# A change to a kernel

A Trainium2 kernel in raw Bass. Each change is traced through the code before it is run; then its result is given, and at the end why.

## The inputs

From the reference program:

~~~python
kernel_name = 'mk_adaln_d1_jaxref_r4_516c7d'
~~~

The reference program's inputs, by name, type and shape:

~~~text
L0_attn_x: float32 [2, 1024, 512]
L0_attn_W_K: float32 [16, 128, 512]
L0_attn_W_Q: float32 [16, 128, 512]
L0_attn_W_V: float32 [16, 128, 512]
L0_attn_W_O: float32 [512, 2048]
L0_ffn_Wg: float32 [512, 8]
L0_ffn_bg: float32 [8]
L0_ffn_Wgate: float32 [6, 512, 256]
L0_ffn_bgate: float32 [6, 256]
L0_ffn_Wup: float32 [6, 512, 256]
L0_ffn_bup: float32 [6, 256]
L0_ffn_Wdown: float32 [6, 256, 512]
L0_ffn_bdown: float32 [6, 512]
L0_ffn_Ws_up: float32 [512, 512]
L0_ffn_bs_up: float32 [512]
L0_ffn_Ws_down: float32 [512, 512]
L0_ffn_bs_down: float32 [512]
L0_c: float32 [2, 512]
L0_wmod: float32 [512, 3072]
~~~

## The kernel

This version passes the check below. Parts that the changes do not touch are left out, as marked.

~~~python
from contextlib import ExitStack
import concourse.bass as bass
from concourse import mybir
F32 = mybir.dt.float32
F32R = mybir.dt.float32r
ACT = mybir.ActivationFunctionType
ALU = mybir.AluOpType
AX = mybir.AxisListType
P = 128
EPS = 1e-5
MASKED = -1e10
def block_kernel(nc, x_in, w_attn, w_mod, c_T, w_router, b_router, w_routed, w_shared_up, w_shared_down,
                 b_shared_up, b_down, out):
    B, S, D = x_in.shape
    H = w_attn.shape[0]
    DC = D // P
    QT = S // P
    NT = B * QT
    W = 512
    NG = S // W
    TG = B * NG
    TPG = W // P
    E = b_router.shape[0]
    NR = w_routed.shape[0]
    NSH = w_shared_down.shape[0]
    NM = NSH + NR
    HC = w_shared_down.shape[2] // D
    HID = HC * P
    SCALE = float(P) ** -0.5
    TOPK = NR
    y_dram = nc.dram_tensor("y_scratch", (B, S, D), F32, kind="Internal").ap()
    x2_dram = nc.dram_tensor("x2_scratch", (B, S, D), F32, kind="Internal").ap()
    def tiles(dram, group):
        b, g = divmod(group, NG)
        return dram[b, g * W:(g + 1) * W, :].rearrange("(t p) d -> p t d", p=P)
# ... lines 36 to 38 left out
    with ExitStack() as ctx:
        def sb(name, shape, dt, c=ctx):
            return c.enter_context(nc.sbuf_tensor(name, shape, dt))
        def sem(name):
            return ctx.enter_context(nc.semaphore(name))
        ident = sb("ident", [P, P], F32)
# ... lines 45 to 50 left out
        sc = sb("sc", [P, DC, B], F32)
        sc_wide = sb("sc_wide", [P, DC * B, P], F32)
        NLN = 2 * TG
        st = sb("st", [P, NLN, TPG, 6], F32)
# ... lines 55 to 125 stand in the diff
        mix = sb("mix", [P, NT, 1 + NR], F32)
        rank = sb("rank", [P, NT, E], F32)
        gs = sb("gs", [P, NT, E], F32)
# ... lines 129 to 134 left out
        ps_s = [ps(f"ps_s{k}", [P, 2, W]) for k in range(2)]
        ps_t = [ps(f"ps_t{k}", [P, W]) for k in range(2)]
# ... lines 137 to 143 stand in the diff
        P_BANK = [0, 1, 0, 1, 0, 1, 0, 1, 1, 0, 0, 1]
        def score_pieces(i):
            return (1, P * (i + 1)) if P * (i + 1) <= W else (2, P * (i + 1) // 2)
# ... lines 147 to 150 left out
        ps_gu = [[ps_s[c][:, k, :] for k in range(2)] for c in range(2)]
        ps_d = [ps_t[0], ps_t[1], ps_g[0], ps_g[1]]
# ... lines 153 to 156 left out
        wmod_loaded = [sem(f"wmod_loaded{v}") for v in range(6)]
# ... lines 158 to 164 left out
        x_loaded = [sem(f"x_loaded{g}") for g in range(NG)]
# ... lines 166 to 169 left out
        ln_rstd = sem("ln_rstd")
        xn_ready = sem("xn_ready")
# ... lines 172 to 177 stand in the diff
        wqkv_rounded = sem("wqkv_rounded")
        wqkv_split = sem("wqkv_split")
        wo_rounded = sem("wo_rounded")
        wo_split = sem("wo_split")
        proj_done = sem("proj_done")
        qk_hi_done = sem("qk_hi_done")
        qk_lo_done = sem("qk_lo_done")
        vT_copied = sem("vT_copied")
        vtr_done = sem("vtr_done")
# ... lines 187 to 195 left out
        pv_done = sem("pv_done")
# ... lines 197 to 199 left out
        wo_done = sem("wo_done")
        acc_done = sem("acc_done")
# ... lines 202 to 209 stand in the diff
        wr_rounded = sem("wr_rounded")
        wr_split = sem("wr_split")
# ... lines 212 to 216 left out
        bd_step = sem("bd_step")
# ... lines 218 to 226 left out
        mixT_done = sem("mixT_done")
        mixT_read = sem("mixT_read")
        bias_done = sem("bias_done")
        bias_added = sem("bias_added")
# ... lines 231 to 237 left out
        F_added = sem("F_added")
# ... lines 239 to 242 left out
        UNITS = H
        ATT = B * UNITS
        @block.sync
        def _(sp):
            sp.dma_start(cT[:, :, :], c_T).then_inc(cT_loaded, 16)
            mod_v = w_mod.rearrange("(k p) n -> p k n", p=P)
            def load_mod(v, dst):
                sp.dma_start(dst, mod_v[:, :, v * D:(v + 1) * D]).then_inc(wmod_loaded[v], 16)
            def load_x(b):
                for g in range(NG):
                    sp.dma_start(x_sb[:, g], tiles(x_in, NG * b + g)).then_inc(x_loaded[g], 16)
# ... lines 254 to 260 left out
            def stream(U, head_qkv, head_wo, par):
                if head_qkv is not None:
                    sp.wait_ge(wqkv_split, 3 * U + 6)
                    load_qkv(head_qkv, 1 - par)
# ... lines 265 to 273 stand in the diff
            load_mod(2, wmod[:, 2])
            sp.wait_ge(wqkv_split, 3)
            load_qkv(2, 0)
            for b in range(B):
# ... lines 278 to 281 left out
                more = b + 1 < B
                stream(u0 + UNITS - 4, UNITS - 1, UNITS - 2, 0)
                stream(u0 + UNITS - 3, 0 if more else None, UNITS - 1, 1)
                if more:
                    stream(u0 + UNITS - 2, 1, 0, 0)
                    sp.wait_ge(score_done, QT * (u0 + UNITS - 1))
                    load_x(b + 1)
# ... lines 289 to 306 stand in the diff
            load_shared(0)
# ... lines 308 to 324 stand in the diff
            sp.wait_ge(gd_split, NSH)
# ... lines 326 to 345 left out
        def _(pool):
# ... lines 347 to 359 left out
            nc.gpsimd.affine_select(out=rest_rows[:, :], in_=rest_rows[:, :], compare_op=ALU.is_ge, fill=0.0,
                                    base=-NB, pattern=[[-1, 1]], channel_multiplier=1).then_inc(const_done, 1)
            pool.wait_ge(const_done, 4)
            nc.gpsimd.affine_select(out=rest_rows[:, :], in_=rest_rows[:, :], compare_op=ALU.is_ge, fill=0.0,
                                    base=2 * NB - 1, pattern=[[-1, 1]], channel_multiplier=-1) \
# ... lines 365 to 375 stand in the diff
                    nc.gpsimd.tensor_tensor(wqkv_lo[:, k], wqkv_raw[:, par, k], wqkv_hi[:, k].bitcast(F32),
                                            ALU.subtract).then_inc(wqkv_split, 1)
            def split_wo(unit, par, loads, first=False):
                pool.wait_ge(wo_loaded[par], 16 * loads)
# ... lines 380 to 385 left out
            half = UNITS // 2
            for b in range(B):
                u0 = b * UNITS
                if b == 0:
                    split_qkv(0, 0, 1, first=True)
# ... lines 391 to 397 stand in the diff
                    split_wo(u0 + 1 + 2 * it, 1, b * half + it + 1)
                    split_qkv(u0 + 3 + 2 * it, 1, b * half + it + 2)
                    split_wo(u0 + 2 + 2 * it, 0, b * half + it + 2)
# ... lines 401 to 407 stand in the diff
                                    ALU.subtract).then_inc(wr_split, 1)
            def split_slice(m, par):
                pool.wait_ge(wf_loaded, 32 * m + 32)
                hi, lo = w_gd[par]
                round_to(hi[:, :, :], wf_raw[:, 0:2]).then_inc(gd_rounded, 1)
                pool.wait_ge(gd_rounded, m + 1)
                nc.gpsimd.tensor_tensor(lo[:, :, :], wf_raw[:, 0:2], hi[:, :, :].bitcast(F32), ALU.subtract) \
                  .then_inc(gd_split, 1)
            def split_up(n, par):
                hi, lo = w_up[par]
                round_to(hi[:, :, :], wf_raw[:, 2:3]).then_inc(up_rounded, 1)
                round_to(bgu[par][:, :, :], bgu_raw).then_inc(bgu_ready, 1)
                pool.wait_ge(up_rounded, n + 1)
# ... lines 421 to 428 stand in the diff
                for par in range(2):
                    m = 2 * it + par + NSH
                    pool.wait_ge(down_done, NT * (m - 1))
# ... lines 432 to 434 left out
        def _(act):
            nc_act = nc.scalar
            act.wait_ge(cT_loaded, 16)
            nc_act.activation(sc[:, :, :], cT[:, :, :], ACT.Exp, scale=-1.0).then_inc(silu_exp, 1)
            def layer_norm_sd(G):
                act.wait_ge(ln_var, G + 1)
                nc_act.activation(sd[:, G], sd[:, G], ACT.Sqrt).then_inc(ln_sd, 1)
            def layer_norm_out(G, dst_hi, col, banks, vec, b, chunks=range(DC)):
                for dc in chunks:
                    act.wait_ge(lnT_done, DC * G + dc + 1)
# ... lines 445 to 454 stand in the diff
                    dst = (q_hi, k_hi)[k // 2][par]
                    nc_act.activation(dst[:, g * W:(g + 1) * W], bank, ACT.Copy,
                                      scale=SCALE if k < 2 else 1.0).then_inc(qk_hi_done, 1)
                else:
                    nc_act.activation(vT[:, g, :], bank, ACT.Copy).then_inc(vT_copied, 1)
# ... lines 460 to 478 left out
            def slot(U, par, has_prev=True, has_next=True, also=lambda i: None):
# ... lines 480 to 504 left out
                if has_next:
# ... lines 506 to 511 stand in the diff
            def next_sd(b):
# ... lines 513 to 532 stand in the diff
                with act.Fori(0, UNITS // 2 - 1) as it:
# ... lines 534 to 546 left out
            def hidden_hi(step, tg, shared=False):
                for c in range(HC):
                    if shared:
                        act.wait_ge(silu_done, HC * step + c + 1)
                    else:
# ... lines 552 to 561 stand in the diff
                        normalise(tg + 1, range(DC // HC * c, DC // HC * (c + 1)))
                    silu(tg, c, lambda c: bsu[:, 0, c:c + 1], first=(tg == 0))
                hidden_hi(tg, tg, shared=True)
                if tg + 2 < TG:
                    layer_norm_sd(TG + tg + 2)
# ... lines 567 to 579 stand in the diff
                    n = 2 * it + par
# ... lines 581 to 586 left out
        def _(dve):
# ... lines 588 to 599 left out
            def layer_norm_stats(G, src):
                for t in range(TPG):
                    v.bn_stats(st[:, G, t], src[:, t]).then_inc(ln_stat, 1)
                for t in range(TPG):
                    dve.wait_ge(ln_stat, TPG * G + t + 1)
# ... lines 605 to 620 stand in the diff
                dve.wait_ge(mod_done, count)
                mod_ps = bank[:, 0:4 * DC * B].rearrange("p (v b) -> p v b", b=B)
                for vec in vecs:
                    rows = slice(vec * DC, (vec + 1) * DC)
                    last = v.tensor_scalar_add(mod_cols[:, rows], mod_ps[:, rows], float(vec % 2))
                last.then_inc(mod_read, 1)
            def gate_row(n, dst, bank, count):
# ... lines 628 to 630 left out
                v.tensor_scalar_add(dst, dst, -1.0).then_inc(gate_step, 1)
                dve.wait_ge(gate_step, 3 * n + 2)
                v.tensor_tensor(bank, bank, dst, ALU.mult).then_inc(gate_step, 1)
# ... lines 634 to 643 stand in the diff
                                       scalar=SCALE if k < 2 else 1.0, in1=hi[par][:, cols].bitcast(F32),
                                       op0=ALU.mult, op1=ALU.subtract).then_inc(qk_lo_done, 1)
            def v_rest(unit, par, g, bank):
# ... lines 647 to 650 left out
            def row_max(unit, i):
                pieces, n = score_pieces(i)
                bank = ps_s[i % 2]
                at = P * i - (pieces - 1) * n
# ... lines 655 to 679 left out
            def slot(U, par, has_prev=True, has_next=True, also=lambda i: None):
# ... lines 681 to 719 left out
                if has_next:
                    v_rest(U + 1, 1 - par, 1, ps_t[1])
                    row_max(U + 1, 0)
# ... lines 723 to 734 stand in the diff
                        if i in (1, 2):
# ... lines 736 to 749 stand in the diff
                if b == 0:
# ... lines 751 to 759 stand in the diff
                if b > 0:
                    last = QT * u0 - QT
# ... lines 762 to 769 stand in the diff
                    for n in range(B):
                        gate_row(n, ga_row[:, n], ps_g[n % 2][:, :], 2 + n)
# ... lines 772 to 777 left out
                slot(u0 + UNITS - 1, 1, has_next=False, also=ahead(b))
                if b + 1 < B:
                    layer_norm_rest(NG * (b + 1), hT_hi, hT_lo, 0, LN_BANKS[0])
# ... lines 781 to 792 stand in the diff
                    for c in range(HC):
                        dve.wait_ge(up_done, HC * step - HC * TG * NSH + c + 1)
                        dve.wait_ge(silu_done, HC * step + c + 1)
# ... lines 796 to 803 left out
            def add_down(m, tg, col=None):
                for k in range(TPG):
                    t = TPG * tg + k
                    dve.wait_ge(down_done, NT * m + t + 1)
                    if col is None:
                        if m == 0:
                            v.tensor_copy(F[:, t], ps_d[k][:, :]).then_inc(F_added, 1)
                        else:
                            dve.wait_ge(F_added, NT * (m - 1) + t + 1)
                            v.tensor_tensor(F[:, t], F[:, t], ps_d[k][:, :], ALU.add).then_inc(F_added, 1)
                    else:
                        dve.wait_ge(F_added, NT * m - NT + t + 1)
                        v.scalar_tensor_tensor(out=F[:, t], in0=ps_d[k][:, :],
# ... lines 817 to 823 stand in the diff
                v.scalar_tensor_tensor(out=bd_raw[:, :], in0=bd[:, :].bitcast(F32), scalar=rest_rows[0:3 * NB, :],
                                       in1=bd_raw[:, :], op0=ALU.mult, op1=ALU.add).then_inc(bd_step, 1)
                dve.wait_ge(bd_step, 2)
                v.tensor_copy(bd[:, :], bd_raw[:, :]).then_inc(bd_step, 1)
            def route():
# ... lines 829 to 863 left out
                v.tensor_tensor(mix[:, :, 1:1 + NR], rank[:, :, 0:NR], ginv[:, :, None].to_broadcast([P, NT, NR]),
                                ALU.mult).then_inc(mix_ready, 1)
                dve.wait_ge(mix_ready, 2)
                for part in range(2):
                    v.tensor_copy(mix3[:, :, part * NB:(part + 1) * NB], mix[:, :, :]).then_inc(mix3_step, 1)
# ... lines 869 to 908 stand in the diff
                    dve.wait_ge(F_added, NT * (NM - 1) + t + 1)
                    v.tensor_tensor(F[:, t], F[:, t], gb_row[:, tg // NG], ALU.mult).then_inc(F_scaled, 1)
# ... lines 911 to 913 left out
            def expert(n, m, par, last=False):
                for tg in range(TG):
# ... lines 916 to 918 left out
                    else:
# ... lines 920 to 925 stand in the diff
                    dve.wait_ge(bgu_ready, n + 1)
                    expert(n, NSH + n, par)
# ... lines 928 to 934 left out
        def _(pe):
            mm = nc.tensor.matmul
# ... lines 937 to 942 left out
            order = [0, 1, 3, 4]
            def mod_columns(n, w, bank):
                mod_ps = bank[:, 0:4 * DC * B].rearrange("p (v b) -> p v b", b=B)
                pe.wait_ge(wmod_loaded[order[n]], 16)
                for dc in range(DC):
                    for k in range(DC):
                        last = mm(mod_ps[:, n * DC + dc, :], w[:, k, dc * P:(dc + 1) * P],
                                  sc[:, k, :], start=(k == 0), stop=(k == DC - 1))
                return last
# ... lines 952 to 1029 left out
            def slot(U, par, has_prev=True, has_next=True, also=None):
# ... lines 1031 to 1150 left out
                p_transpose(U, 7, p_used)
                if has_next:
# ... lines 1153 to 1159 stand in the diff
                def used(dc):
                    if g == 0:
# ... lines 1162 to 1175 left out
            for b in range(B):
                u0 = b * UNITS
                if b == 0:
                    normalised_T(0, 0)
# ... lines 1180 to 1188 stand in the diff
                scores(u0, 0, 0)
                scores(u0, 0, 1)
# ... lines 1191 to 1214 left out
            def gate_chunk(step, par, tg, c, shared=False, first=False):
                for k in range(1 if shared else 2):
                    if not first:
                        pe.wait_ge((silu_done, hid_lo_done)[k], HC * step - HC + c + 1)
                    hi, lo = (w_gd, w_up)[k][par]
                    for dc in range(DC):
                        at = dc * HID + c * P
# ... lines 1222 to 1225 left out
            def gates_up(step, m, par, tg, shared=False):
                if tg == 0:
                    pe.wait_ge(gd_split, m + 1)
                    if not shared:
# ... lines 1230 to 1236 stand in the diff
                        pe.wait_ge(gateT_ready, tg + 2 if tg + 1 < TG else TG)
                    if isinstance(m, int) and m == 0 and tg == TG - 1 and k == 0:
                        pe.wait_ge(route_step, 1)
                    if isinstance(m, int) and m == 0 and tg == 0:
                        if k == 0:
                            pe.wait_ge(gateT_ready, 1)
                            pe.wait_ge(mod_read, 2 + 2 * B)
                    else:
                        pe.wait_ge(F_added, NT * m + TPG * (tg - 1) + k + 1)
# ... lines 1246 to 1252 stand in the diff
                    if tg == 0:
                        if dc == 0:
# ... lines 1255 to 1288 left out
            pe.wait_ge(F_added, NT - 2 * TPG + 1)
            gate_T = gateT[:, :, :].rearrange("e g w -> e (g w)")
            for t in range(NT):
# ... lines 1292 to 1320 stand in the diff
                    for tg in range(TG):
# ... lines 1322 to 1327 left out
def kernel(**inputs):
# ... lines 1329 to 1332 left out
    H, Dh, D = a["attn_W_Q"].shape
    DC = D // P
    NR, _, HID = a["ffn_Wgate"].shape
    HC = HID // P
    NSH = a["ffn_Ws_up"].shape[1] // HID
# ... lines 1338 to 1366 left out
~~~

## The check

Each version is built for the chip and then run in the instruction-level simulator with its race detector on. The run must end, and the outputs must be finite and agree with the reference within bounds. A version can fail by a data race, a semaphore race, a deadlock, NaN or inf, wrong values, a read of memory that it has not written, or a refusal by the build. The simulator fills memory that was never written with NaN and refuses most reads of bytes that still belong to an earlier tile. The race detector takes semaphore waits and drains, with what follows from them, as order. Queue order serves between TensorE's matmuls and transposes, except in the row-tile case below; on another engine it does not order a compute instruction's write after an earlier compute instruction's read, whatever the distance. It also counts as data races, when nothing orders them, two engines on one PSUM bank and 32-partition quadrant, reads included; two matmuls from different row tiles of one tiling mode into one bank and quadrant; and two Pool instructions in which different Q7 cores both read or both write the same 16 partitions, the cores being counted from each operand's start partition. A wait on an engine's compute instruction covers its earlier compute instructions. Most reads of SBUF or PSUM bytes last written under another tensor's name are refused, padding included.

## Change 1, to the kernel above

~~~diff
--- before.py
+++ after.py
@@ -55,71 +55,73 @@
         mv = sb("mv", [P, NLN, TPG, 2], F32)
         sd = sb("sd", [P, NLN, TPG], F32)
         rstd = sb("rstd", [P, NLN, TPG], F32)
+        w_gd = [None, None]
+        with ExitStack() as y:
+            acc = sb("acc", [P, QT, D], F32, y)
+        w_gd[1] = [sb(f"w_gd_{part}1", [P, 2, HC * D], F32R) for part in ("hi", "lo")]
         attn = ExitStack()
         hT_hi = sb("hT_hi", [P, DC, S], F32R, attn)
         hT_lo = sb("hT_lo", [P, DC, S], F32R, attn)
-        q_hi, q_lo, k_hi, k_lo = [], [], [], []
-        for par in range(2):
-            if par == 0:
-                with ExitStack() as ln:
-                    x_sb = sb("x_sb", [P, NG, TPG, D], F32, ln)
-            q_hi.append(sb(f"q_hi{par}", [P, S], F32R, attn))
-            q_lo.append(sb(f"q_lo{par}", [P, S], F32R, attn))
-            k_hi.append(sb(f"k_hi{par}", [P, S], F32R, attn))
-            k_lo.append(sb(f"k_lo{par}", [P, S], F32R, attn))
-        v_hi = [sb(f"v_hi{par}", [P, QT, P], F32R, attn) for par in range(2)]
-        v_lo = [sb(f"v_lo{par}", [P, QT, P], F32R, attn) for par in range(2)]
+        with ExitStack() as ln:
+            x_sb = sb("x_sb", [P, NG, TPG, D], F32, ln)
+        def qk(par):
+            return [sb(f"{name}{par}", [P, S], F32R, attn) for name in ("q_hi", "q_lo", "k_hi", "k_lo")]
+        def values_sb(par):
+            return [sb(f"{name}{par}", [P, QT, P], F32R, attn) for name in ("v_hi", "v_lo")]
+        qk_even = qk(0)
         vT = sb("vT", [P, NG, W], F32, attn)
         wqkv_raw = sb("wqkv_raw", [P, 2, 3, DC, P], F32, attn)
-        wo_raw = sb("wo_raw", [P, 2, D], F32, attn)
         wqkv_hi = sb("wqkv_hi", [P, 3, DC, P], F32R, attn)
         wqkv_lo = sb("wqkv_lo", [P, 3, DC, P], F32R, attn)
+        v_even = values_sb(0)
+        q_hi, q_lo, k_hi, k_lo = zip(qk_even, qk(1))
+        v_hi, v_lo = zip(v_even, values_sb(1))
+        wo_raw = sb("wo_raw", [P, 2, D], F32, attn)
         wo_hi = sb("wo_hi", [P, D], F32R, attn)
         wo_lo = sb("wo_lo", [P, D], F32R, attn)
         probs = sb("probs", [P, 2, S], F32, attn)
         z_hi = sb("z_hi", [P, S], F32R, attn)
         z_lo = sb("z_lo", [P, S], F32R, attn)
-        acc = sb("acc", [P, QT, D], F32, attn)
+        with ExitStack() as mod:
+            wmod = sb("wmod", [P, 3, DC, D], F32, mod)
+            mod_rows = sb("mod_rows", [B, 2, D], F32, mod)
+        pT_hi = [sb(f"pT_hi{g}", [P, 4 * (g + 1), W], F32R, attn) for g in range(NG)]
+        pT_lo = [sb(f"pT_lo{g}", [P, 4 * (g + 1), W], F32R, attn) for g in range(NG)]
         ga_row = sb("ga_row", [P, B, D], F32, attn)
         nmax = sb("nmax", [P, QT], F32, attn)
         rsum = sb("rsum", [P, 2, QT], F32, attn)
         rinv = sb("rinv", [P, 2, QT], F32, attn)
-        with ExitStack() as mod:
-            wmod = sb("wmod", [P, 3, DC, D], F32, mod)
-        pT_hi = [sb(f"pT_hi{g}", [P, 4 * (g + 1), W], F32R, attn) for g in range(NG)]
-        pT_lo = [sb(f"pT_lo{g}", [P, 4 * (g + 1), W], F32R, attn) for g in range(NG)]
         attn.close()
         F = sb("F", [P, NT, D], F32)
         wmod2 = F[:, 0:3 * DC].rearrange("p (v k) d -> p v k d", k=DC)
+        yb = F[:, 3 * TPG:4 * TPG]
+        y_of = [yb] * NG + [acc[:, TPG * g:TPG * (g + 1)] for g in range(NG)]
         with ExitStack() as ln:
             xb = sb("xb", [P, 2, TPG, D], F32, ln)
         w_up = [[sb(f"w_up_{part}{par}", [P, 1, HC * D], F32R) for part in ("hi", "lo")] for par in range(2)]
         route_tmp = xb[:, 0].rearrange("p t d -> p (t d)")
-        h2_hi = sb("h2_hi", [P, DC, B * S], F32R)
-        with ExitStack() as ln:
-            early = sb("early", [P, DC, B * S], F32, ln)
-        h2_lo = sb("h2_lo", [P, DC, B * S], F32R)
-        yb = [F[:, 3 * TPG:4 * TPG], early[:, :, (TG - 1) * W:TG * W]]
         wf_land = sb("wf_land", [P, 3 * HC * D + 2 * HC], F32)
         wf_raw = wf_land[:, 0:3 * HC * D].rearrange("p (a f) -> p a f", a=3)
         bgu_raw = wf_land[:, 3 * HC * D:].rearrange("p (a c) -> p a c", a=2)
-        with ExitStack() as end:
-            x2b = sb("x2b", [P, 2, TPG, D], F32, end)
-        w_gd = [[sb(f"w_gd_{part}{par}", [P, 2, HC * D], F32R) for part in ("hi", "lo")] for par in range(2)]
-        hid_hi = [sb(f"hid_hi{par}", [P, HC, W], F32R) for par in range(2)]
-        hid_lo = [sb(f"hid_lo{par}", [P, HC, W], F32R) for par in range(2)]
-        hid = sb("hid", [P, HC, W], F32)
-        gb_row = sb("gb_row", [P, B, D], F32)
         wr_raw = sb("wr_raw", [P, DC, E], F32)
         wr_hi = sb("wr_hi", [P, DC, E], F32R)
         wr_lo = sb("wr_lo", [P, DC, E], F32R)
         br = sb("br", [E, 1], F32)
+        bsu = sb("bsu", [P, NSH, HC], F32)
+        with ExitStack() as end:
+            x2b = sb("x2b", [P, 2, TPG, D], F32, end)
+        w_gd[0] = [sb(f"w_gd_{part}0", [P, 2, HC * D], F32R) for part in ("hi", "lo")]
+        h2_hi = sb("h2_hi", [P, DC, B * S], F32R)
+        h2_lo = sb("h2_lo", [P, DC, B * S], F32R)
+        hid_hi = [sb(f"hid_hi{par}", [P, HC, W], F32R) for par in range(2)]
+        hid_lo = [sb(f"hid_lo{par}", [P, HC, W], F32R) for par in range(2)]
+        hid = sb("hid", [P, HC, W], F32)
         bgu = [sb(f"bgu{par}", [P, 2, HC], F32) for par in range(2)]
-        bsu = sb("bsu", [P, NSH, HC], F32)
         NB = 1 + NR
         with ExitStack() as gates:
             gateT = sb("gateT", [E, TG, W], F32, gates)
         wT = sb("wT", [3 * NB, TG, W], F32R)
+        gb_row = sb("gb_row", [P, B, D], F32)
         bd_raw = sb("bd_raw", [3 * NB, D], F32)
         bd = sb("bd", [3 * NB, D], F32R)
         mix3 = sb("mix3", [P, NT, 3 * NB], F32R)
@@ -137,7 +139,8 @@
         ps_g = [ps(f"ps_g{k}", [P, W]) for k in range(2)]
         S_BANKS = [ps_s[k // 2][:, k % 2, :] for k in range(4)]
         LN_BANKS = [S_BANKS, [ps_t[0][:, :], ps_t[1][:, :]] + S_BANKS[:2]]
-        FIRST_PROJ = [ps_g[0][:, :], ps_g[1][:, :]] + S_BANKS
+        FIRST_ORDER = [0, 2, 4, 1, 3, 5]
+        FIRST_PROJ = [ps_g[0][:, :], S_BANKS[3], ps_g[1][:, :], S_BANKS[0], S_BANKS[2], S_BANKS[1]]
         PROJ_BANK = [0, 0, 1, 0, 1, 1]
         PV_BANK = [0, 1]
         WO_BANK = [0, 1, 0, 1, 1, 0, 0, 1]
@@ -172,6 +175,9 @@
         lnT_done = sem("lnT_done")
         ln_affine = sem("ln_affine")
         ln_hi = sem("ln_hi")
+        ln_hi_odd = sem("ln_hi_odd")
+        rows_done = sem("rows_done")
+        rows_copied = sem("rows_copied")
         ln_lo = sem("ln_lo")
         wqkv_loaded = [sem(f"wqkv_loaded{k}") for k in range(2)]
         wo_loaded = [sem(f"wo_loaded{k}") for k in range(2)]
@@ -202,8 +208,9 @@
         y_ready = sem("y_ready")
         y_stored = sem("y_stored")
         xb_loaded = [sem(f"xb_loaded{k}") for k in range(2)]
-        yb_loaded = [sem(f"yb_loaded{k}") for k in range(2)]
+        yb_loaded = sem("yb_loaded")
         small_loaded = sem("small_loaded")
+        bd_loaded = sem("bd_loaded")
         x2b_loaded = [sem(f"x2b_loaded{k}") for k in range(2)]
         x2_ready = sem("x2_ready")
         x2_stored = sem("x2_stored")
@@ -265,9 +272,11 @@
                 if head_wo is not None:
                     sp.wait_ge(wo_split, U + 1)
                     load_wo(head_wo, par)
-            for v in range(2):
-                load_mod(v, wmod[:, v])
-            load_x(0)
+            load_mod(0, wmod[:, 0])
+            sp.dma_start(x_sb[:, 0], tiles(x_in, 0)).then_inc(x_loaded[0], 16)
+            load_mod(1, wmod[:, 1])
+            for g in range(1, NG):
+                sp.dma_start(x_sb[:, g], tiles(x_in, g)).then_inc(x_loaded[g], 16)
             for head in range(2):
                 load_qkv(head, head)
                 load_wo(head, head)
@@ -289,18 +298,18 @@
                     stream(u0 + UNITS - 1, 2, 1, 1)
                 else:
                     sp.wait_ge(proj_done, 6 * ATT)
+                    sp.wait_ge(vtr_done, 2 * ATT)
                     sp.wait_ge(score_done, QT * (ATT - 1))
-                    sp.dma_start(xb[:, 0], tiles(x_in, 0)).then_inc(xb_loaded[0], 16)
-                    sp.dma_start(yb[0], tiles(y_dram, 0)).then_inc(yb_loaded[0], 16)
                     load_mod(3, wmod2[:, 0])
                     load_mod(4, wmod2[:, 1])
+                    sp.dma_start(xb[:, 0], tiles(x_in, 0)).then_inc(xb_loaded[0], 16)
+                    sp.dma_start(yb, tiles(y_dram, 0)).then_inc(yb_loaded, 16)
                     sp.dma_start(xb[:, 1], tiles(x_in, 1)).then_inc(xb_loaded[1], 16)
-                    load_mod(5, wmod2[:, 2])
-                for g in range(NG):
-                    sp.wait_ge(y_ready, QT * b + TPG * (g + 1))
-                    sp.dma_start(tiles(y_dram, NG * b + g), acc[:, TPG * g:TPG * (g + 1), :]).then_inc(y_stored, 16)
-            sp.wait_ge(y_stored, 16 * TG)
-            sp.dma_start(yb[1], tiles(y_dram, 1)).then_inc(yb_loaded[1], 16)
+                if more:
+                    for g in range(NG):
+                        sp.wait_ge(y_ready, QT * b + TPG * (g + 1))
+                        sp.dma_start(tiles(y_dram, NG * b + g), acc[:, TPG * g:TPG * (g + 1), :]) \
+                          .then_inc(y_stored, 16)
             def load_shared(m):
                 sp.dma_start(wf_raw[:, 0, :], w_shared_up[m]).then_inc(wf_loaded, 16)
                 sp.dma_start(wf_raw[:, 1, :], w_shared_down[m]).then_inc(wf_loaded, 16)
@@ -308,17 +317,21 @@
             sp.dma_start(wr_raw[:, :, :], w_router).then_inc(small_loaded, 16)
             sp.dma_start(br[:, :], b_router).then_inc(small_loaded, 16)
             sp.dma_start(bsu[:, :, :], b_shared_up).then_inc(small_loaded, 16)
-            for part in range(3):
-                sp.dma_start(bd_raw[part * NB:(part + 1) * NB, :], b_down).then_inc(small_loaded, 16)
+            load_mod(5, wmod2[:, 2])
             for tg in range(TG):
                 sp.wait_ge(x2_ready, tg + 1)
-                sp.dma_start(tiles(x2_dram, tg), yb[tg % 2]).then_inc(x2_stored, 16)
+                sp.dma_start(tiles(x2_dram, tg), y_of[tg]).then_inc(x2_stored, 16)
+                if tg + 1 < NG:
+                    sp.wait_ge(x2_stored, 16 * (tg + 1))
+                    sp.wait_ge(xn_ready, TPG * (TG + tg + 1))
+                    sp.dma_start(yb, tiles(y_dram, tg + 1)).then_inc(yb_loaded, 16)
                 if tg + 2 < TG:
                     sp.wait_ge(lnT_done, DC * (TG + tg + 1))
                     sp.dma_start(xb[:, tg % 2], tiles(x_in, tg + 2)).then_inc(xb_loaded[tg % 2], 16)
-                    sp.wait_ge(x2_stored, 16 * (tg + 1))
-                    sp.wait_ge(xn_ready, TPG * (TG + tg + 1))
-                    sp.dma_start(yb[tg % 2], tiles(y_dram, tg + 2)).then_inc(yb_loaded[tg % 2], 16)
+                if tg == 0:
+                    sp.wait_ge(y_ready, NT)
+                    for part in range(3):
+                        sp.dma_start(bd_raw[part * NB:(part + 1) * NB, :], b_down).then_inc(bd_loaded, 16)
                 if tg == 1:
                     sp.wait_ge(gd_split, 1)
                     load_shared(1)
@@ -365,11 +378,18 @@
               .then_inc(const_done, 1)
             def round_to(hi, raw):
                 return nc.gpsimd.tensor_tensor(hi, raw, ones.to_broadcast(list(raw.shape)), ALU.mult)
-            def split_qkv(unit, par, loads, first=False):
+            def layer_norm_apply(G, src, dst):
+                pool.wait_ge(ln_rstd, G + 1)
+                for t in range(TPG):
+                    nc.gpsimd.tensor_scalar(dst[:, t], src[:, t], mv[:, G, t, 0:1], rstd[:, G, t:t + 1],
+                                            ALU.subtract, ALU.mult).then_inc(xn_ready, 1)
+            def split_qkv(unit, par, loads, first=False, after_all=False):
                 for k in range(3):
                     if k == 0:
                         pool.wait_ge(wqkv_loaded[par], 16 * loads)
-                    if not first:
+                    if after_all:
+                        pool.wait_ge(proj_done, 6 * unit)
+                    elif not first:
                         pool.wait_ge(proj_done, 6 * unit - 6 + 2 * k + 2)
                     round_to(wqkv_hi[:, k], wqkv_raw[:, par, k]).then_inc(wqkv_rounded, 1)
                     pool.wait_ge(wqkv_rounded, 3 * unit + k + 1)
@@ -391,7 +411,7 @@
                 else:
                     pool.wait_ge(y_stored, 16 * NG * b)
                 nc.gpsimd.memset(acc[:, :, :], 0.0).then_inc(acc_zeroed, 1)
-                split_qkv(u0 + 1, 1, b * half + 1)
+                split_qkv(u0 + 1, 1, b * half + 1, after_all=True)
                 split_wo(u0, 0, b * half + 1, first=(b == 0))
                 with pool.Fori(0, half - 1) as it:
                     split_qkv(u0 + 2 + 2 * it, 0, b * half + it + 2)
@@ -401,7 +421,21 @@
                 if b + 1 < B:
                     split_qkv(u0 + UNITS, 0, (b + 1) * half + 1)
                 split_wo(u0 + UNITS - 1, 1, (b + 1) * half)
-            pool.wait_ge(small_loaded, 16 * 6)
+                if b + 1 < B:
+                    for g in range(NG):
+                        layer_norm_apply(NG * (b + 1) + g, x_sb[:, g], x_sb[:, g])
+            def add_x(tg):
+                pool.wait_ge(xb_loaded[tg % 2], 16 * (tg // 2 + 1))
+                if tg < NG:
+                    pool.wait_ge(yb_loaded, 16 * (tg + 1))
+                else:
+                    pool.wait_ge(y_ready, TPG * (tg + 1))
+                nc.gpsimd.tensor_tensor(y_of[tg], y_of[tg], xb[:, tg % 2], ALU.add).then_inc(x2_ready, 1)
+            def add_and_apply(tg):
+                add_x(tg)
+                layer_norm_apply(TG + tg, y_of[tg], xb[:, tg % 2])
+            add_and_apply(0)
+            pool.wait_ge(small_loaded, 16 * 3)
             round_to(wr_hi[:, :, :], wr_raw[:, :, :]).then_inc(wr_rounded, 1)
             pool.wait_ge(wr_rounded, 1)
             nc.gpsimd.tensor_tensor(wr_lo[:, :, :], wr_raw[:, :, :], wr_hi[:, :, :].bitcast(F32),
@@ -421,8 +455,12 @@
                 pool.wait_ge(gd_split, n + NSH + 1)
                 nc.gpsimd.tensor_tensor(lo[:, :, :], wf_raw[:, 2:3], hi[:, :, :].bitcast(F32), ALU.subtract) \
                   .then_inc(up_split, 1)
-            for m in range(NSH):
-                split_slice(m, m % 2)
+            pool.wait_ge(pv_done, 2 * (ATT - 1))
+            split_slice(0, 0)
+            for tg in range(1, TG):
+                add_and_apply(tg)
+            pool.wait_ge(x2_stored, 16 * TG)
+            split_slice(1, 1)
             nc.gpsimd.memset(ones, 1.0).then_inc(up_split, 1)
             pool.wait_ge(mix_ready, 2)
             with pool.Fori(0, NR // 2) as it:
@@ -445,10 +483,11 @@
                     bank = banks[dc % len(banks)]
                     nc_act.activation(bank, bank, ACT.Identity, bias=mod_cols[:, vec * DC + dc, b:b + 1],
                                       scale=mod_cols[:, (vec + 1) * DC + dc, b:b + 1]).then_inc(ln_affine, 1)
-                    act.wait_ge(ln_affine, DC * G + dc + 1)
-                    nc_act.activation(dst_hi[:, dc, col:col + W], bank, ACT.Copy).then_inc(ln_hi, 1)
-            def proj_hi(unit, par, k, banks=[ps_g[n][:, :] for n in PROJ_BANK]):
-                act.wait_ge(proj_done, 6 * unit + k + 1)
+                    if dc % 2 == 0:
+                        act.wait_ge(ln_affine, DC * G + dc + 1)
+                        nc_act.activation(dst_hi[:, dc, col:col + W], bank, ACT.Copy).then_inc(ln_hi, 1)
+            def proj_hi(unit, par, k, banks=[ps_g[n][:, :] for n in PROJ_BANK], order=range(6)):
+                act.wait_ge(proj_done, 6 * unit + order.index(k) + 1)
                 g = k % NG
                 bank = banks[k]
                 if k < 4:
@@ -506,6 +545,7 @@
                     v_round(U + 1, 1 - par, 0, ps_t[0])
                 softmax_exp(U, par, 7)
                 p_round(U, 6)
+                also(6)
                 if has_next:
                     v_round(U + 1, 1 - par, 1, ps_t[1])
                 p_round(U, 7)
@@ -513,20 +553,23 @@
                 def also(i):
                     if b + 1 < B and i in (3, 4):
                         layer_norm_sd(NG * (b + 1) + i - 3)
-                    elif b + 1 == B and i == 4:
+                    elif b + 1 == B and i == 6:
                         layer_norm_sd(TG)
                 return also
             for b in range(B):
                 u0 = b * UNITS
                 if b == 0:
-                    for g in range(NG):
-                        layer_norm_sd(g)
+                    layer_norm_sd(0)
+                    for n in range(2):
+                        act.wait_ge(rows_done, n + 1)
+                        nc_act.activation(mod_rows[:, n, :], ps_g[n][0:B, :], ACT.Copy).then_inc(rows_copied, 1)
                     act.wait_ge(mod_read, 1)
+                    layer_norm_sd(1)
                     layer_norm_out(0, hT_hi, 0, LN_BANKS[0], 0, 0)
                 for g in range(1, NG):
                     layer_norm_out(NG * b + g, hT_hi, g * W, LN_BANKS[g], 0, b)
-                for k in range(6):
-                    proj_hi(u0, 0, k, FIRST_PROJ)
+                for k in FIRST_ORDER:
+                    proj_hi(u0, 0, k, FIRST_PROJ, FIRST_ORDER)
                 for g in range(NG):
                     v_round(u0, 0, g, ps_t[g])
                 slot(u0, 0, has_prev=False)
@@ -552,10 +595,11 @@
                         act.wait_ge(hidden_ready, HC * step - HC * TG * NSH + c + 1)
                     nc_act.activation(hid_hi[tg % 2][:, c, :], hid[:, c, :], ACT.Copy).then_inc(hid_hi_done, 1)
             act.wait_ge(mod_read, 2 + B)
-            act.wait_ge(y_stored, 16 * TG)
+            act.wait_ge(acc_done, QT * ATT)
             normalise(0, range(DC))
             layer_norm_sd(TG + 1)
-            act.wait_ge(small_loaded, 16 * 6)
+            act.wait_ge(small_loaded, 16 * 3)
+            act.wait_ge(y_ready, NT)
             for tg in range(TG):
                 for c in range(HC):
                     if tg + 1 < TG:
@@ -567,13 +611,19 @@
                 act.wait_ge(router_done, tg + 1)
                 nc_act.activation(gateT[:, tg, :], ps_d[tg][0:E, :], ACT.Identity, bias=br[:, 0:1]) \
                       .then_inc(gateT_ready, 1)
+            def copy_mixT(tg):
+                act.wait_ge(mixT_done, tg + 1)
+                nc_act.activation(wT[:, tg, :], ps_gu[tg % 2][1][0:3 * NB, :], ACT.Copy).then_inc(mixT_read, 1)
             for m in range(1, NSH):
                 for tg in range(TG):
-                    if m == 1 and tg == 2:
+                    if m == 1 and tg == 0:
                         act.wait_ge(route_shift, 1)
                         nc_act.activation(sel[:, :, :], gs[:, :, :], ACT.Exp).then_inc(route_exp, 1)
                     for c in range(HC):
                         silu(TG * m + tg, c, lambda c: bsu[:, m, c:c + 1])
+                    if m == 1 and tg < 2:
+                        copy_mixT(2 * tg)
+                        copy_mixT(2 * tg + 1)
                     hidden_hi(TG * m + tg, tg, shared=True)
             with act.Fori(0, NR // 2) as it:
                 for par in range(2):
@@ -605,16 +655,23 @@
                     v.bn_aggr(mv[:, G, t], st[:, G, t]).then_inc(ln_agg, 1)
                 dve.wait_ge(ln_agg, TPG * (G + 1))
                 v.tensor_scalar_add(sd[:, G], mv[:, G, :, 1], EPS).then_inc(ln_var, 1)
-            def layer_norm_apply(G, src, dst):
+            def layer_norm_rstd(G):
                 dve.wait_ge(ln_sd, G + 1)
                 v.reciprocal(rstd[:, G], sd[:, G]).then_inc(ln_rstd, 1)
+            def layer_norm_apply(G, src, dst):
+                layer_norm_rstd(G)
                 dve.wait_ge(ln_rstd, G + 1)
                 for t in range(TPG):
                     v.tensor_scalar(dst[:, t], src[:, t], mv[:, G, t, 0:1], rstd[:, G, t:t + 1],
                                     ALU.subtract, ALU.mult).then_inc(xn_ready, 1)
             def layer_norm_rest(G, dst_hi, dst_lo, col, banks, chunks=range(DC)):
                 for dc in chunks:
-                    dve.wait_ge(ln_hi, DC * G + dc + 1)
+                    if dc % 2 == 0:
+                        dve.wait_ge(ln_hi, (DC * G + dc) // 2 + 1)
+                    else:
+                        dve.wait_ge(ln_affine, DC * G + dc + 1)
+                        v.tensor_copy(dst_hi[:, dc, col:col + W], banks[dc % len(banks)]).then_inc(ln_hi_odd, 1)
+                        dve.wait_ge(ln_hi_odd, (DC * G + dc) // 2 + 1)
                     v.tensor_tensor(dst_lo[:, dc, col:col + W], banks[dc % len(banks)],
                                     dst_hi[:, dc, col:col + W].bitcast(F32), ALU.subtract).then_inc(ln_lo, 1)
             def modulation_columns(vecs, count, bank):
@@ -634,10 +691,10 @@
                 dve.wait_ge(gate_step, 3 * n + 3)
                 v.scalar_tensor_tensor(out=dst, in0=bank, scalar=0.25, in1=dst, op0=ALU.max, op1=ALU.mult) \
                  .then_inc(mod_read, 1)
-            def proj_lo(unit, par, k, banks=[ps_g[n][:, :] for n in PROJ_BANK]):
+            def proj_lo(unit, par, k, banks=[ps_g[n][:, :] for n in PROJ_BANK], order=range(4)):
                 if k >= 4:
                     return
-                dve.wait_ge(qk_hi_done, 4 * unit + k + 1)
+                dve.wait_ge(qk_hi_done, 4 * unit + order.index(k) + 1)
                 cols = slice((k % NG) * W, (k % NG + 1) * W)
                 hi, lo = ((q_hi, q_lo), (k_hi, k_lo))[k // 2]
                 v.scalar_tensor_tensor(out=lo[par][:, cols], in0=banks[k],
@@ -723,12 +780,9 @@
                 add_out(U, par, 3)
                 p_rest(U, 7)
                 also(7)
-            def add_x(tg):
-                dve.wait_ge(xb_loaded[tg % 2], 16 * (tg // 2 + 1))
-                dve.wait_ge(yb_loaded[tg % 2], 16 * (tg // 2 + 1))
-                v.tensor_tensor(yb[tg % 2], yb[tg % 2], xb[:, tg % 2], ALU.add).then_inc(x2_ready, 1)
+            def stats_x2(tg):
                 dve.wait_ge(x2_ready, tg + 1)
-                layer_norm_stats(TG + tg, yb[tg % 2])
+                layer_norm_stats(TG + tg, y_of[tg])
             def ahead(b):
                 def also(i):
                     if b + 1 < B:
@@ -736,14 +790,14 @@
                             dve.wait_ge(x_loaded[i - 1], 16 * (b + 2))
                             layer_norm_stats(NG * (b + 1) + i - 1, x_sb[:, i - 1])
                         if i in (4, 5):
-                            layer_norm_apply(NG * (b + 1) + i - 4, x_sb[:, i - 4], x_sb[:, i - 4])
+                            layer_norm_rstd(NG * (b + 1) + i - 4)
                     else:
-                        if i == 2:
-                            add_x(0)
                         if i == 4:
                             modulation_columns((2, 3), 2 + B, ps_g[0][:, :])
-                        if i == 5:
-                            layer_norm_apply(TG, yb[0], xb[:, 0])
+                        if i == 6:
+                            stats_x2(0)
+                        if i == 7:
+                            layer_norm_rstd(TG)
                 return also
             for b in range(B):
                 u0 = b * UNITS
@@ -751,9 +805,11 @@
                     for g in range(NG):
                         dve.wait_ge(x_loaded[g], 16)
                         layer_norm_stats(g, x_sb[:, g])
-                    for g in range(NG):
+                        if g == 0:
+                            layer_norm_apply(g, x_sb[:, g], x_sb[:, g])
+                    modulation_columns((0, 1), 1, ps_t[0][:, :])
+                    for g in range(1, NG):
                         layer_norm_apply(g, x_sb[:, g], x_sb[:, g])
-                    modulation_columns((0, 1), 1, ps_t[0][:, :])
                     layer_norm_rest(0, hT_hi, hT_lo, 0, LN_BANKS[0])
                 for g in range(1, NG):
                     layer_norm_rest(NG * b + g, hT_hi, hT_lo, g * W, LN_BANKS[g])
@@ -762,8 +818,9 @@
                     for t in range(QT):
                         dve.wait_ge(acc_done, last + t + 1)
                         v.tensor_tensor(acc[:, t], acc[:, t], ga_row[:, b - 1], ALU.mult).then_inc(y_ready, 1)
-                for k in range(4):
-                    proj_lo(u0, 0, k, FIRST_PROJ)
+                order = [k for k in FIRST_ORDER if k < 4]
+                for k in order:
+                    proj_lo(u0, 0, k, FIRST_PROJ, order)
                 for g in range(NG):
                     v_rest(u0, 0, g, ps_t[g])
                 if b == 0:
@@ -781,12 +838,7 @@
                 z_rest(u0 + UNITS - 1, 1, 1)
                 for t in range(TPG, QT):
                     add_out(u0 + UNITS - 1, 1, t)
-            for t in range(QT):
-                dve.wait_ge(acc_done, QT * (ATT - 1) + t + 1)
-                v.tensor_tensor(acc[:, t], acc[:, t], ga_row[:, B - 1], ALU.mult).then_inc(y_ready, 1)
             def normalise_rest(tg):
-                if tg == TG - 1:
-                    dve.wait_ge(x2_stored, 16 * TG)
                 layer_norm_rest(TG + tg, h2_hi, h2_lo, tg * W, LN2_BANKS[min(tg, 1)])
             def hidden(step, tg, par=None):
                 if par is not None:
@@ -817,7 +869,7 @@
                                                scalar=mix[:, t, bass.ds(col, 1)], in1=F[:, t],
                                                op0=ALU.mult, op1=ALU.add).then_inc(F_added, 1)
             def split_biases():
-                dve.wait_ge(small_loaded, 16 * 6)
+                dve.wait_ge(bd_loaded, 16 * 3)
                 v.tensor_copy(bd[:, :], bd_raw[:, :]).then_inc(bd_step, 1)
                 dve.wait_ge(bd_step, 1)
                 dve.wait_ge(const_done, 5)
@@ -869,40 +921,41 @@
                 dve.wait_ge(mix3_step, 2)
                 v.tensor_tensor(mix3[:, :, 2 * NB:3 * NB], mix[:, :, :], mix3[:, :, 0:NB].bitcast(F32),
                                 ALU.subtract).then_inc(mix3_step, 1)
-            dve.wait_ge(y_stored, 16 * TG)
-            add_x(1)
             normalise_rest(0)
-            layer_norm_apply(TG + 1, yb[1], xb[:, 1])
+            for t in range(QT):
+                dve.wait_ge(acc_done, QT * (ATT - 1) + t + 1)
+                v.tensor_tensor(acc[:, t], acc[:, t], ga_row[:, B - 1], ALU.mult).then_inc(y_ready, 1)
+            stats_x2(1)
+            layer_norm_rstd(TG + 1)
             for tg in range(TG):
                 if tg + 1 < TG:
                     normalise_rest(tg + 1)
                 if tg + 2 < TG:
-                    add_x(tg + 2)
+                    stats_x2(tg + 2)
                 hidden(tg, tg)
                 if tg + 2 < TG:
-                    layer_norm_apply(TG + tg + 2, yb[tg % 2], xb[:, tg % 2])
+                    layer_norm_rstd(TG + tg + 2)
                 if tg == 0:
                     for n in range(B):
                         gate_row(B + n, gb_row[:, n], ps_g[n][:, :], 3 + B + n)
                 else:
+                    if tg == TG - 1:
+                        split_biases()
                     add_down(0, tg - 1)
-            split_biases()
             dve.wait_ge(gateT_back, 1)
             v.tensor_copy(gs[:, :, :], ps_d[0][:, 0:NT * E].rearrange("p (t e) -> p t e", e=E)) \
              .then_inc(route_step, 1)
+            route()
+            dve.wait_ge(x2_stored, 16 * NG)
             for step in range(TG, NSH * TG):
+                if step == NSH * TG - 1:
+                    for k in range(TPG):
+                        t = NT - TPG + k
+                        dve.wait_ge(bias_done, k + 1)
+                        dve.wait_ge(F_added, t + 1)
+                        v.tensor_tensor(F[:, t], F[:, t], ps_d[k][:, :], ALU.add).then_inc(bias_added, 1)
                 hidden(step, step % TG)
-                if step == NSH * TG - 1:
-                    for tg in range(TG):
-                        dve.wait_ge(mixT_done, tg + 1)
-                        v.tensor_copy(wT[:, tg, :], ps_gu[tg % 2][1][0:3 * NB, :]).then_inc(mixT_read, 1)
                 add_down((step - 1) // TG, (step - 1) % TG)
-                if step == TG + 1:
-                    route()
-            for t in range(NT):
-                dve.wait_ge(bias_done, t + 1)
-                dve.wait_ge(F_added, NT * (NSH - 1) - TPG + t + 1 if t >= NT - TPG else NT * (NSH - 1) + t + 1)
-                v.tensor_tensor(F[:, t], F[:, t], ps_d[t % TPG][:, :], ALU.add).then_inc(bias_added, 1)
             def finish(tg):
                 dve.wait_ge(x2b_loaded[tg % 2], 16 * (tg // 2 + 1))
                 for t in range(TPG * tg, TPG * (tg + 1)):
@@ -920,6 +973,7 @@
                         add_down(m, tg - 1, n + 1)
                         if last:
                             finish(tg - 1)
+            dve.wait_ge(bias_added, TPG)
             with dve.Fori(0, NR // 2 - 1) as it:
                 for par in range(2):
                     n = 2 * it + par
@@ -1153,7 +1207,16 @@
                     score_read(U, 7)
                     scores(N, Q, 1)
             for n in range(2):
-                last = mod_columns(n, wmod[:, n], ps_t[0][:, :])
+                pe.wait_ge(wmod_loaded[n], 16)
+                for k in range(DC):
+                    last = mm(ps_g[n][0:B, :], sc[:, k, :], wmod[:, n, k, :], start=(k == 0), stop=(k == DC - 1))
+                last.then_inc(rows_done, 1)
+            for n in range(2):
+                pe.wait_ge(rows_copied, n + 1)
+                for dc in range(DC):
+                    at = (n * DC + dc) * B
+                    last = nc.tensor.transpose(ps_t[0][:, at:at + B], mod_rows[:, n, dc * P:(dc + 1) * P],
+                                               ident[0:B, 0:B])
             last.then_inc(mod_done, 1)
             def normalised_T(b, g):
                 G = NG * b + g
@@ -1180,9 +1243,8 @@
                     normalised_T(0, 1)
                 else:
                     out_read(u0 - 1, QT - 1)
-                for k in range(6):
-                    if k < NG:
-                        pe.wait_ge(ln_lo, DC * (NG * b + k + 1))
+                for k in FIRST_ORDER:
+                    pe.wait_ge(ln_lo, DC * (NG * b + k % NG + 1))
                     project(u0, 0, k, FIRST_PROJ)
                 for g in range(NG):
                     v_transpose(u0, g, ps_t[g])
@@ -1230,7 +1292,7 @@
                         pe.wait_ge(up_split, m - NSH + 2)
                 for c in range(HC):
                     gate_chunk(step, par, tg, c, shared)
-            def down(step, m, par, tg):
+            def down(step, m, par, tg, biases=False):
                 pe.wait_ge(hid_lo_done, HC * step + HC)
                 for k in range(TPG):
                     if isinstance(m, int) and m == 0 and k == (tg + 1) % TG:
@@ -1246,7 +1308,9 @@
                     for c in range(HC):
                         last = product(ps_d[k][:, :], [h[tg % 2][:, c, k * P:(k + 1) * P] for h in (hid_hi, hid_lo)],
                                        [w[:, 1, c * D:(c + 1) * D] for w in w_gd[par]],
-                                       c == 0, c == HC - 1)
+                                       c == 0, c == HC - 1 and not biases)
+                    if biases:
+                        last = mm(ps_d[k][:, :], wT[:, tg, k * P:(k + 1) * P], bd[:, :], start=False, stop=True)
                     last.then_inc(down_done, 1)
             def normalised2_T(tg, chunks):
                 def used(dc):
@@ -1292,29 +1356,34 @@
                 last = nc.tensor.transpose(ps_d[0][:, t * E:(t + 1) * E], gate_T[:, t * P:(t + 1) * P],
                                            ident[0:E, 0:E])
             last.then_inc(gateT_back, 1)
+            def mix_transpose(tg):
+                for t in range(TPG):
+                    last = nc.tensor.transpose(ps_gu[tg % 2][1][0:3 * NB, t * P:(t + 1) * P],
+                                               mix3[:, TPG * tg + t, :].bitcast(F32), ident[:, :])
+                last.then_inc(mixT_done, 1)
             for step in range(TG, NSH * TG):
+                tg = step - TG
+                if tg == TG - 1:
+                    pe.wait_ge(mixT_read, TG)
+                    for k in range(TPG):
+                        pe.wait_ge(F_added, NT + TPG * (tg - 2) + k + 1)
+                        mm(ps_d[k][:, :], wT[:, tg, k * P:(k + 1) * P], bd[:, :], start=True, stop=True) \
+                          .then_inc(bias_done, 1)
                 gates_up(step, step // TG, step // TG % 2, step % TG, shared=True)
-                if step == NSH * TG - 1:
+                if tg == 0:
+                    down(step - 1, 0, 0, TG - 1)
                     pe.wait_ge(mix3_step, 3)
-                    for tg in range(TG):
-                        if tg >= 2:
-                            pe.wait_ge(mixT_read, tg - 1)
-                        for t in range(TPG):
-                            last = nc.tensor.transpose(ps_gu[tg % 2][1][0:3 * NB, t * P:(t + 1) * P],
-                                                       mix3[:, TPG * tg + t, :].bitcast(F32), ident[:, :])
-                        last.then_inc(mixT_done, 1)
-                down(step - 1, (step - 1) // TG, (step - 1) // TG % 2, (step - 1) % TG)
-            w_T = wT[:, :, :].rearrange("e g w -> e (g w)")
-            pe.wait_ge(bd_step, 3)
-            pe.wait_ge(mixT_read, TG)
-            for t in range(NT):
-                if t < TPG:
-                    pe.wait_ge(F_added, NT * (NSH - 1) + NT - 2 * TPG + t + 1)
+                    mix_transpose(0)
+                    mix_transpose(1)
                 else:
-                    pe.wait_ge(bias_added, t - TPG + 1)
-                mm(ps_d[t % TPG][:, :], w_T[:, t * P:(t + 1) * P], bd[:, :], start=True, stop=True) \
-                  .then_inc(bias_done, 1)
-            pe.wait_ge(bias_added, NT)
+                    if tg == 1:
+                        pe.wait_ge(mixT_read, 2)
+                        pe.wait_ge(bd_step, 3)
+                        mix_transpose(2)
+                        mix_transpose(3)
+                    if tg == TG - 1:
+                        pe.wait_ge(bias_added, TPG)
+                    down(step - 1, 1, 1, tg - 1, biases=True)
             with pe.Fori(0, NR // 2) as it:
                 for par in range(2):
                     m = NSH + 2 * it + par
~~~

### Trace

1. Inventory, hunk by hunk.
 - SBUF layout: acc is freed at once and w_gd[1] takes its bytes. q/k, v, wo_raw, pT, h2, hid, wf_land, x2b and w_gd[0] move. mod_rows is new. yb is one buffer in F[:,12:16], and y_of = [yb, yb, acc low, acc high].
 - PSUM: FIRST_ORDER is new and FIRST_PROJ gets other banks.
 - Semaphores: ln_hi_odd, rows_done, rows_copied and bd_loaded are new; yb_loaded becomes one semaphore.
 - SP: new load order; batch 1's y is no longer stored; x2 stores come from y_of; bd_raw loads late.
 - Pool: layer_norm_apply, add_x, and the splits interleaved with them.
 - ACT: even-chunk hi copies, mod_rows copies, copy_mixT, new waits.
 - DVE: stats_x2, layer_norm_rstd, odd-chunk hi copies, early route, `dve.wait_ge(x2_stored, 16 * NG)`, late bias.
 - PE: modulation rows, FIRST_ORDER projection, mix_transpose, biases added in down.

2. Sizes. PROJ_BANK has 6 entries for 3·NG pieces, so NG=2, S=1024, QT=8. LN_BANKS, batches and `min(tg,1)` fit B=2, TG=4, NT=16, D=512, DC=4. ps_gu has two c entries, so HC=2. acc is 8·512·4 = 16 KiB; w_gd hi1 and lo1 are 8 KiB each, so hi1 covers acc[0:4] (y_of[2]) and lo1 covers acc[4:8] (y_of[3]).

3. Can Pool write w_gd[1] while its own applies still read acc? Before hi1 stands `pool.wait_ge(x2_stored, 16 * TG)`; the last store waited on x2_ready 4, and that add follows apply(TG+2), so reads of acc[0:4] are covered. Before lo1 stands `pool.wait_ge(gd_rounded, m + 1)`, a wait on a Pool instruction later than apply(TG+3), so acc[4:8] is covered too. DVE's stats precede ln_rstd, for which Pool waits. That overlay holds.

4. F and xb. F is 32 KiB over hT_hi and hT_lo; `sp.wait_ge(proj_done, 6 * ATT)` covers their readers. xb (16 KiB) lies on q/k of par 0; `score_done, QT * (ATT - 1)` covers units through ATT-2, the last even one. wf_land (12 KiB + 16 B) lies on vT and wqkv_raw; vtr_done 2·ATT and proj_done cover them. w_gd[0] reaches the front of v_hi0; `pool.wait_ge(pv_done, 2 * (ATT - 1))` covers that.

5. h2, hid and pT. ACT's first h2_hi write follows `act.wait_ge(acc_done, QT * ATT)`, after every attention product. DVE's odd chunks and h2_lo follow ln_affine or ln_hi from that ACT stream. bd_raw loads after y_ready NT. These close by those lines.

6. Is y_dram read after it is written? SP has no y_stored wait in front of the yb load. Pool waits `y_stored, 16 * NG * b` before batch 1's memset, then splits units whose projections feed proj_done 6·ATT. SP waits for that count, so the stores precede the load.

7. Modulation rows. PE writes ps_g[n][0:B], ACT copies into mod_rows and raises rows_copied, PE waits `rows_copied, n + 1` and transposes partitions 0..B-1 with ident[0:B,0:B]. Column (n·DC+dc)·B matches the view "(v b)". mod_rows has its writer before its first read. The wait for sc is in left-out lines.

8. FIRST_ORDER. proj_hi waits on order.index(k)+1, and proj_lo's order is [0,2,1,3], the order in which ACT raises qk_hi_done. PE waits `ln_lo, DC * (NG * b + k % NG + 1)`. Even chunks give ln_hi (4G+dc)/2+1. DVE's odd copy is waited on through ln_hi_odd. The counts agree.

9. yb's reuse for tg=1. After store 0 SP has `sp.wait_ge(x2_stored, 16 * (tg + 1))`, here 16, with only store 0 issued, then xn_ready 4·5=20, which covers Pool's apply. Nothing is ambiguous there.

10. Now the remaining x2 stores, by hand. The old loop waited x2_stored 16 in trip 0 and 32 in trip 1, both before stores 2 and 3. In the new loop the wait stands under `if tg + 1 < NG:`, so only in trip 0.
 - Trip 1: wait x2_ready 2, store 1 from yb (+16), wait lnT_done 24, load xb[1], wait gd_split 1, load_shared(1).
 - Trip 2: wait x2_ready 3, store 2 from acc[0:4] (+16).
 - Trip 3: wait x2_ready 4, store 3 (+16).
 Does anything between stores 1 and 2 wait for store 1's completion? lnT_done comes from PE, gd_split and x2_ready from Pool; Pool's only x2_stored wait is for 64, after add_and_apply(3). So nothing does, and stores 1 and 2 can be in flight together.

11. Who waits at an intermediate value? DVE has `dve.wait_ge(x2_stored, 16 * NG)`, that is 32, after route(). With store 0 landed the count is 16, and the next 16 may come from a mixture of stores 1 and 2. The Trainium skill's DMA page says two DMAs in flight on one semaphore can let such a wait pass before the earlier has landed, and that completion is not FIFO per issuing engine.

12. Could DVE know of store 1 by other means? Before route() it waits, among others, on acc_done, x2_ready, ln_sd, hidden and down counts and gateT_back. Those lead to Pool's adds, ACT and PE's slice-0 work. None follows Pool's wait for 64, which stands before split_slice(1). The wait matters: at step TG, add_down(0,3) writes F[:,12:16], the bytes store 1 reads. Thus the same hole can also let that write overlap the store.

13. Remaining places. In down with biases the last product has stop false and the wT·bd product start false, same ps_d bank, on PE in order; bd_step 3 and mixT_read are waited for before. For the last group, bias_done and bias_added go around the bank's reuse. yb_loaded's next load is issued only after Pool has used the earlier one. xn_ready passes from DVE to Pool only after batch 0's waits. No earlier fault emerges.

14. Weighing. The layout and Pool overlays hold on the printed lines. The fault that likely stands is the wait for 32 on x2_stored, since the intermediate wait went. It is structural, holding on every schedule, whereas the overwrite of yb needs an unlucky one. The forecast is a semaphore race reported at that wait.

Verdict before the run: it fails with a semaphore race (chance of passing: 9 in 100).

### Result

The version passed the check.

## Why change 1 passed

A near version failed with a data race:

~~~text
PsumBankConflict: PSUM bank conflict (core 0): PE WRITE(ps_s0) and the earlier Activation WRITE(ps_s0) both use PSUM bank 0, partitions 0-31, and nothing orders them: the earlier instruction is Activation instruction #15 and engine PE is only synchronized with Activation instructions through #11.
Prior Instruction I-679 : ACT Activation wait:S[lnT_done]>=7 out=[dt.float32@ps_s0_set:[[1024, 128], [1, 512]]] in=[dt.float32@ps_s0_set:[[1024, 128], [1, 512]], dt.float32@mod_cols_set+4:[[32, 128], [1, 1]], dt.float32@mod_cols_set+12:[[32, 128], [1, 1]], 0] func=ActivationFunctionType.Identity  update:S[ln_affine]++1
[cut]
~~~

From that version to this one:

~~~diff
--- before.py
+++ after.py
@@ -141,5 +141,5 @@
         LN_BANKS = [S_BANKS, [ps_t[0][:, :], ps_t[1][:, :]] + S_BANKS[:2]]
         FIRST_ORDER = [0, 2, 4, 1, 3, 5]
-        FIRST_PROJ = [ps_g[0][:, :], ps_g[1][:, :]] + S_BANKS
+        FIRST_PROJ = [ps_g[0][:, :], S_BANKS[3], ps_g[1][:, :], S_BANKS[0], S_BANKS[2], S_BANKS[1]]
         PROJ_BANK = [0, 0, 1, 0, 1, 1]
         PV_BANK = [0, 1]
~~~

The delicate place is the reordered first projection. PE issues `FIRST_ORDER = [0, 2, 4, 1, 3, 5]`, and for pieces 0, 2 and 4 `ln_lo, DC * (NG * b + k % NG + 1)` waits only for normalisation group 0. Group 1 may still be in its banks, `[ps_t[0][:, :], ps_t[1][:, :]] + S_BANKS[:2]`.

The line that keeps it right is `FIRST_PROJ = [ps_g[0][:, :], S_BANKS[3], ps_g[1][:, :], S_BANKS[0], S_BANKS[2], S_BANKS[1]]`. The early pieces use ps_g[0], ps_g[1] and S_BANKS[2], none of them a group 1 bank; group 0's use of S_BANKS[2] is covered by ln_lo 4. S_BANKS[3], [0] and [1] serve pieces 1, 3 and 5, which wait for ln_lo 8.

In the near version piece 2 was in S_BANKS[0]. The message's Activation waits for lnT_done 7, which is G=1, dc=2, the first half of ps_s0: that bank. The printed part of the message names no PE instruction, but piece 2 is the only piece of the near version's first projection that goes to that bank before PE waits for ln_lo 8. The rule comes from the check's statement and the PSUM page: two engines on one bank and quadrant need an order. The old 0 to 5 order was protected because piece 1 waited for group 1 before piece 2.

On a chip. No chip run of this version is shown, and a pass in the simulator leaves that open.

The trace in hindsight. Step 8 checked FIRST_ORDER's semaphore counts and never laid FIRST_PROJ's banks over LN_BANKS[1], the place that decides the near version.

Step 14 went wrong as a forecast: "holding on every schedule" assumed that the checker reports `dve.wait_ge(x2_stored, 16 * NG)`. Step 10's recount stands: nothing printed waits for store 1 before store 2 is issued. The passing version has that code, and the run reported no race. Why the checker accepts the shared count is not shown. Step 12 is false where it lets the write of F[:,12:16] overlap store 1: `add_down(0, 3)` waits for down_done 13 to 16, PE issues those products only after `gates_up` at step TG has waited for gd_split 2, and Pool raises gd_split to 2 only after `pool.wait_ge(x2_stored, 16 * TG)`. So the printed code refutes the overwrite of yb that steps 12 and 14 fear; only whether the checker reports the wait for 32 could not be settled from it.

The DMA page says completion is not FIFO per issuing engine and that such a shared count can pass early, but the write to yb's bytes does not rest on that wait.

To carry over. When a change reorders matmuls so that some start after only one of two normalisation groups, lay each early matmul's PSUM bank over the banks the other group may still be using.
